# A change to a kernel

A Trainium2 kernel in raw Bass. Each change is traced through the code before it is run; then its result is given, and at the end why.

## The inputs

From the reference program:

~~~python
kernel_name = 'mk_decoder_postln_d2_seqx_r8_53abc7'
~~~

The reference program's inputs, by name, type and shape:

~~~text
x: float32 [32, 64, 256]
ctx_2048: float32 [32, 64, 256]
L0_attn_Wq: float32 [256, 256]
L0_attn_Wk: float32 [256, 256]
L0_attn_Wv: float32 [256, 256]
L0_attn_Wo: float32 [256, 256]
L0_attn_gamma: float32 [16]
L0_attn_beta: float32 [16]
L0_xattn_q_w: float32 [256, 256]
L0_xattn_q_b: float32 [256]
L0_xattn_k_w: float32 [256, 256]
L0_xattn_k_b: float32 [256]
L0_xattn_v_w: float32 [256, 256]
L0_xattn_v_b: float32 [256]
L0_xattn_k_img_w: float32 [256, 256]
L0_xattn_k_img_b: float32 [256]
L0_xattn_v_img_w: float32 [256, 256]
L0_xattn_v_img_b: float32 [256]
L0_xattn_o_w: float32 [256, 256]
L0_xattn_o_b: float32 [256]
L0_xattn_norm_q_w: float32 [256]
L0_xattn_norm_k_w: float32 [256]
L0_xattn_norm_k_img_w: float32 [256]
L0_ffn_Wg: float32 [16, 256]
L0_ffn_W1: float32 [16, 176, 256]
L0_ffn_W3: float32 [16, 176, 256]
L0_ffn_W2: float32 [16, 256, 176]
L0_ffn_Ws1: float32 [352, 256]
L0_ffn_Ws3: float32 [352, 256]
L0_ffn_Ws2: float32 [256, 352]
L1_attn_Wq: float32 [256, 256]
L1_attn_Wk: float32 [256, 64]
L1_attn_Wv: float32 [256, 64]
L1_attn_Wo: float32 [256, 256]
L1_xattn_Wq: float32 [256, 256]
L1_xattn_Wk: float32 [256, 256]
L1_xattn_Wv: float32 [256, 256]
L1_ffn_rw1: float32 [256, 128]
L1_ffn_rw2: float32 [128, 8]
L1_ffn_w1: float32 [8, 256, 1024]
L1_ffn_b1: float32 [8, 1024]
L1_ffn_w2: float32 [8, 1024, 256]
L1_ffn_b2: float32 [8, 256]
~~~

## The kernel

This version passes the check below. Parts that the changes do not touch are left out, as marked.

~~~python
import concourse.bass as bass
from concourse import mybir
from contextlib import ExitStack
import numpy as np
F32 = mybir.dt.float32
U32 = mybir.dt.uint32
ACT = mybir.ActivationFunctionType
ALU = mybir.AluOpType
AX = mybir.AxisListType.X
BATCH, SEQ, DIM = 32, 64, 256
TOKENS = BATCH * SEQ
P = 128
TILES = TOKENS // P
TG = 4
GROUPS = TILES // TG
GTOK = TG * P
KC = DIM // P
PER = P // SEQ
GSEQ = TG * PER
# ... lines 20 to 23 left out
H16, D16 = 16, 16
H32, D32 = 32, 8
EPS_LN, EPS_RMS = 1e-5, 1e-6
NEG = -1.0e30
class Event:
    def __init__(self, es, nc, name, per, primed=False, step=1, continues=None):
        self.per, self.step, self.primed = per, step, primed
        if continues is None:
            self.sem, self.base = es.enter_context(nc.semaphore(name)), 0
        else:
            assert not primed and not continues.primed and not continues.base
            self.sem, self.base = continues.sem, GROUPS * continues.per * continues.step
    def prime(self, engine):
        engine.sem_inc(self.sem, self.per * self.step)
    def at(self, g, k):
        return g * (self.per * self.step) + (k + 1 + (self.per if self.primed else 0)) * self.step + self.base
class Chain:
    def __init__(self, es, nc, name, per):
        self.sem, self.per, self.k = es.enter_context(nc.semaphore(name)), per, 0
# ... lines 43 to 48 left out
class Ring:
    def __init__(self, banks, full, emptied, uses):
        self.banks, self.full, self.emptied, self.uses = banks, full, emptied, uses
        self.at = {name: i for i, (name, _) in enumerate(uses)}
        self.next = 0
        assert len(uses) % 2 == 0 and len(self.at) == len(uses) == full.per
# ... lines 55 to 75 left out
    def wait_emptied(self, engine, g, name):
        i = self.at[name]
        e = self.emptied[self.uses[i][1]]
        engine.wait_ge(e.sem, e.at(g, self.rank(i)))
# ... lines 80 to 83 left out
def per_tile(name, engine):
    return [((name, t), engine) for t in range(TG)]
def staggered(*stages):
    last = max(lag for _, lag in stages)
    return [(name, step - lag) for step in range(TG + last) for name, lag in stages if 0 <= step - lag < TG]
class Core:
    def __init__(self, es, nc, x, h, d, keys_first, continues=None):
        self.x, self.h, self.d, self.keys_first = x, h, d, keys_first
        self.nb = h // 8
        self.lag = 1 if keys_first else 2
        self.w = PER * (d + 1)
        self.events = {}
# ... lines 96 to 102 stand in the diff
        self.pt_full = ev("pt_full", TG * 2)
        self.pt_used = ev("pt_used", TG * 2)
        self.o_full = ev("o_full", TG)
        self.o_done = ev("o_done", TG)
    def uses(self):
        return [((self.x + n, t), {"otr": "A", "out": "D"}[n]) for n, t in self.tail()]
# ... lines 109 to 123 stand in the diff
                    pe.wait_ge(c.pt_used.sem, c.pt_used.at(g, 2 * (t - 2) + 1))
                m, lo = divmod(8 * b, hc)
                for s in range(PER):
                    last = nc.tensor.matmul(S[u % 4][s * SEQ:(s + 1) * SEQ, :],
                                            still[:, m, t * P + s * SEQ:t * P + (s + 1) * SEQ],
                                            masked[:, m, t * PER + s, lo:lo + 8, :], start=True, stop=True)
                last.then_inc(c.s_full.sem, 1)
        if not c.keys_first and 0 <= step - 1 < TG:
            t = step - 1
            for b in range(2):
                pe.wait_ge(c.p_ready.sem, c.p_ready.at(g, 2 * t + b))
                for j in range(4):
                    last = nc.tensor.transpose(S[(2 * t + b) % 4][:, j * P:(j + 1) * P],
                                               weights[:, t % 2, 8 * b + 2 * j:8 * b + 2 * j + 2, :], ident[:])
                last.then_inc(c.pt_full.sem, 1)
        if 0 <= step - c.lag < TG:
            t = step - c.lag
            o = OB[t % 2]
            if t >= 2:
                pe.wait_ge(c.o_done.sem, c.o_done.at(g, t - 2))
            if c.keys_first:
                pe.wait_ge(c.p_ready.sem, c.p_ready.at(g, c.nb * t + c.nb - 1))
# ... lines 146 to 167 left out
        if 0 <= step - c.lag - 2 < TG:
# ... lines 169 to 171 left out
            out_product(ring.bank((c.x + "out", t)), t).then_inc(ring.full.sem, 1)
def core_outputs(nc, dve, g, c, t, OB, O, den, chain, eps):
# ... lines 174 to 182 left out
    if c.keys_first:
        to = O[:, t % 2, :].rearrange("p (s j d) -> p j s d", s=2, d=c.d)
    else:
        to = O[:, t % 2, :].rearrange("p (j s d) -> p j s d", s=2, d=c.d)
    nc.vector.tensor_tensor(to, got[:, :, :, 0:c.d], sums.unsqueeze(3).broadcast_to([P, n, 2, c.d]),
                            ALU.mult).then_inc(c.o_done.sem, 1)
def core_turned_output(nc, act, g, c, t, ring, OT):
    name = (c.x + "otr", t)
    ring.wait_full(act, g, name)
    src = ring.bank(name)[:, 0:KC * P]
    if c.keys_first:
        src = src.rearrange("p (s a q) -> p a s q", s=PER, a=2)
        dst = OT[:, :, t * P:(t + 1) * P].rearrange("p a (s q) -> p a s q", s=PER)
    else:
# ... lines 197 to 209 stand in the diff
        self.events = {}
        def ev(name):
            self.events[name] = Event(es, nc, f"{x}{name}", TG, continues=continues and continues.events[name])
            return self.events[name]
        self.stats = ev("stats")
        self.rstd = ev("rstd")
        self.done = ev("done")
# ... lines 217 to 225 left out
    def apply(self, nc, dve, g, t, x, mv, rs):
        dve.wait_ge(self.rstd.sem, self.rstd.at(g, t))
        nc.vector.tensor_scalar(x, x, mv[:, t, 0:1], rs[:, t:t + 1], ALU.subtract,
                                ALU.mult).then_inc(self.done.sem, 1)
# ... lines 230 to 233 left out
        src, dst = heads(S[u % 4][:], 8), W[:, t % 2, 8 * b:8 * b + 8, :]
# ... lines 235 to 242 left out
def softmax_act(nc, act, g, c, ring, S, W, WT, OT, scale):
    for step in range(TG + c.lag + 1):
        if step < TG:
            for b in range(2):
                act.wait_ge(c.s_used.sem, c.s_used.at(g, 2 * step + b))
                part = W[:, step % 2, 8 * b:8 * b + 8, :]
                nc.scalar.activation(part, part, ACT.Exp, scale=scale).then_inc(c.p_ready.sem, 1)
        if 0 <= step - 1 < TG:
            for b in range(2):
                u = 2 * (step - 1) + b
                act.wait_ge(c.pt_full.sem, c.pt_full.at(g, u))
                nc.scalar.activation(WT[:, (step - 1) % 2, 4 * b:4 * b + 4, :],
                                     S[u % 4][:].rearrange("p (j q) -> p j q", j=4),
                                     ACT.Copy).then_inc(c.pt_used.sem, 1)
        if 0 <= step - c.lag - 1 < TG:
            core_turned_output(nc, act, g, c, step - c.lag - 1, ring, OT)
def turned(nc, act, g, ring, name, dst, n):
    ring.wait_full(act, g, name)
    nc.scalar.activation(dst, ring.bank(name)[:, 0:n * P].rearrange("p (m q) -> p m q", m=n),
                         ACT.Copy).then_inc(ring.emptied["A"].sem, 1)
def turn(nc, pe, g, ring, name, sources, ident):
    for m, src in enumerate(sources):
        last = nc.tensor.transpose(ring.bank(name)[:, m * P:(m + 1) * P], src, ident[:])
# ... lines 266 to 269 left out
        last = nc.tensor.matmul(dst, stills[i], movings[i], start=i == 0, stop=i == n - 1)
    return last
def chunks(x, t):
    return [x[:, m, t * P:(t + 1) * P] for m in range(KC)]
def layer0(nc, es, io, fx):
    PJ, SB, OB = fx.PJ, fx.SB, fx.OB
    la = Core(es, nc, "la_", H16, D16, True)
    xa = Core(es, nc, "xa_", H16, D16, False)
    xq_steps = staggered(("xa_xtr", 0), ("xa_q", 1), ("xa_trq", 3))
    fx.linear_core, fx.softmax_core = la, xa
    rt_steps = staggered(("r_xtr", 0), ("r_logit", 1))
    eng = {"xa_xtr": "A", "xa_q": "D", "xa_trq": "A", "r_xtr": "A", "r_logit": "D"}
    uses = [((n, t), e) for n, e in (("la_qk", "D"), ("la_v", "A"), ("xa_k", "D"), ("xa_v", "D"), ("la_tr", "A"),
                                     ("xa_trk", "A")) for t in range(TG)]
    uses += la.uses() + [((n, t), eng[n]) for n, t in xq_steps] + xa.uses() + [((n, t), eng[n]) for n, t in rt_steps]
    def ev(name, per, primed=False, step=1):
        return Event(es, nc, "l0_" + name, per, primed, step)
    full = ev("full", len(uses), True)
    emptied = {k: ev("emptied" + k, sum(e == k for _, e in uses), True) for k in "AD"}
    ring = Ring(PJ, full, emptied, uses)
# ... lines 290 to 294 left out
    ld_x, ld_xt, ld_c = ev("ld_x", 1, step=16), ev("ld_xt", 1, step=16), ev("ld_c", 1, step=16)
    sq = ev("sq", TG)
    ss = ev("ss", 1)
    root = ev("root", 1)
    qn = ev("qn", TG)
    ssk, ssq = ev("ssk", TG), ev("ssq", TG)
# ... lines 301 to 304 left out
    fx.norms = (ln1, ln2)
# ... lines 306 to 308 left out
    with ExitStack() as mem:
        def sb(name, shape):
            return mem.enter_context(nc.sbuf_tensor("l0_" + name, shape, F32))
# ... lines 312 to 320 left out
        QB, QN = sb("QB", [P, TG, 2 * DIM]), sb("QN", [P, TG, 2 * DIM])
        wnat = QN[:].rearrange("p (n m) o -> p n m o", n=2)[:, :, :, 0:DIM]
        QB2 = sb("QB2", [P, TG, 2 * DIM])
        QKT, QKT2 = sb("QKT", [P, 2 * KC, GTOK]), sb("QKT2", [P, 2 * KC, GTOK])
        QM, KM = sb("QM", [P, KC, GSEQ, 8, SEQ]), sb("KM", [P, KC, GSEQ, 8, SEQ])
        W, WT = sb("W", [P, 2, H16, SEQ]), sb("WT", [P, 2, H16 // 2, P])
        SQ = WT[:].rearrange("p a j q -> p (a j q)").rearrange("p (t o) -> p t o", t=TG)
        V, V2 = sb("V", [P, TG, H16, 2 * 17]), sb("V2", [P, TG, PER, 8, 2 * 17])
        O, OT = sb("O", [P, 2, DIM]), sb("OT", [P, KC, GTOK])
# ... lines 330 to 333 left out
        with nc.Block() as block:
# ... lines 335 to 361 left out
            def _(pool):
                nc.gpsimd.memset(V[:], 0.0)
                nc.gpsimd.memset(V2[:], 0.0).then_inc(zeroed, 1)
# ... lines 365 to 387 left out
            def _(act):
# ... lines 389 to 392 left out
                with act.Fori(0, GROUPS) as g:
# ... lines 394 to 396 left out
                    for t in range(TG):
                        name = ("la_v", t)
                        ring.wait_full(act, g, name)
                        for s in range(PER):
                            half = slice(s * SEQ, (s + 1) * SEQ)
                            last = nc.scalar.activation(V[half, t, :, s * 17:s * 17 + 16],
                                                        heads(ring.bank(name)[half, 0:DIM], H16), ACT.Copy)
                        last.then_inc(emptied["A"].sem, 1)
                    act.wait_ge(ss.sem, ss.at(g, 0))
                    nc.scalar.activation(RS[:], SS[:], ACT.Sqrt, bias=fx.epsln[:, 0:1],
                                         scale=1.0 / D16).then_inc(root.sem, 1)
                    for t in range(TG):
                        ring.wait_emptied(act, g, ("xa_k", t))
                        nc.scalar.activation(SQ[:, t, 0:DIM], QB2[:, t, DIM:2 * DIM], ACT.Square,
# ... lines 411 to 416 stand in the diff
                        if step < TG:
                            for b in range(la.nb):
                                act.wait_ge(la.s_used.sem, la.s_used.at(g, step * la.nb + b))
                                part = W[:, step % 2, 8 * b:8 * b + 8, :]
                                nc.scalar.activation(part, part, ACT.Square, scale=0.25).then_inc(la.p_ready.sem, 1)
                        if 0 <= step - la.lag - 1 < TG:
                            core_turned_output(nc, act, g, la, step - la.lag - 1, ring, OT)
                    for n, t in xq_steps:
                        if n == "xa_xtr":
                            turned(nc, act, g, ring, (n, t), XT[:, :, t * P:(t + 1) * P], KC)
# ... lines 427 to 430 left out
                        else:
                            turned(nc, act, g, ring, (n, t), QKT2[:, 0:KC, t * P:(t + 1) * P], KC)
                    softmax_act(nc, act, g, xa, ring, SB, W, WT, OT, 0.25)
                    for n, t in rt_steps:
                        if n == "r_xtr":
                            turned(nc, act, g, ring, (n, t), XT[:, :, t * P:(t + 1) * P], KC)
# ... lines 437 to 442 left out
            def _(dve):
# ... lines 444 to 447 left out
                nc.vector.tensor_scalar(betab[:], fx.ones[:], gb[:, 1:2], None, ALU.mult).then_inc(folded, 1)
# ... lines 449 to 458 left out
                with dve.Fori(0, GROUPS) as g:
# ... lines 460 to 483 left out
                    for t in range(TG):
                        name = ("xa_v", t)
                        ring.wait_full(dve, g, name)
                        for a in range(2):
                            half = slice(a * SEQ, (a + 1) * SEQ)
                            last = nc.vector.tensor_tensor(
                                V2[half, t, :, :, a * 17:a * 17 + 16],
# ... lines 491 to 495 left out
                    for t in range(TG):
                        nc.vector.tensor_tensor(heads(QN[:, t, :], 32), heads(QB[:, t, :], 32),
                                                RS[:, t, :].unsqueeze(2).broadcast_to([P, 32, 16]),
                                                ALU.mult).then_inc(qn.sem, 1)
                    for t in range(TG):
                        dve.wait_ge(kr.sem, kr.at(g, t))
                        nc.vector.scalar_tensor_tensor(out=QB2[:, t, DIM:2 * DIM], in0=QB2[:, t, DIM:2 * DIM],
# ... lines 503 to 509 stand in the diff
                            for b in range(la.nb):
                                u = step * la.nb + b
                                dve.wait_ge(la.s_full.sem, la.s_full.at(g, u))
# ... lines 513 to 520 stand in the diff
                            t = step - la.lag - 2
                            if t == 0:
                                dve.wait_ge(ld_x.sem, ld_x.at(g, 0))
                                dve.wait_ge(kept_x.sem, kept_x.at(g, -1))
                            residual("la_out", t, XIN[:, t, :], ln1)
                        if 0 <= step - la.lag - 3 < TG:
                            ln1.apply(nc, dve, g, step - la.lag - 3, X[:, step - la.lag - 3, :], mv, rs)
                    for n, t in xq_steps:
# ... lines 529 to 532 left out
                        elif n == "xa_trq":
                            dve.wait_ge(qr.sem, qr.at(g, t))
                            nc.vector.scalar_tensor_tensor(out=QB2[:, t, 0:DIM], in0=QB2[:, t, 0:DIM],
                                                           scalar=s2[:, TG + t:TG + t + 1], in1=nq[:],
                                                           op0=ALU.mult, op1=ALU.mult).then_inc(qn2.sem, 1)
                    for step in range(TG + xa.lag + 3):
# ... lines 539 to 547 left out
                    for t in range(TG):
                        name = ("r_logit", t)
                        ring.wait_full(dve, g, name)
                        nc.vector.tensor_scalar(fx.LG[:, bass.ds(g * TG + t, 1), :], ring.bank(name)[:, 0:E0].unsqueeze(1),
                                                1.0, None, ALU.mult).then_inc(emptied["D"].sem, 1)
                dve_chain.close()
            @block.tensor
            def _(pe):
# ... lines 556 to 569 left out
                with pe.Fori(0, GROUPS) as g:
# ... lines 571 to 592 left out
                    for t in range(TG):
                        ring.before_fill(pe, g, ("la_tr", t))
                        pe.wait_ge(qn.sem, qn.at(g, t))
                        turn(nc, pe, g, ring, ("la_tr", t), [QN[:, t, i * P:(i + 1) * P] for i in range(4)], fx.ident)
                    for t in range(TG):
                        ring.before_fill(pe, g, ("xa_trk", t))
                        pe.wait_ge(kn2.sem, kn2.at(g, t))
                        turn(nc, pe, g, ring, ("xa_trk", t),
# ... lines 601 to 607 stand in the diff
                            ring.wait_emptied(pe, g, ("xa_xtr", t))
                            dst = ring.bank((n, t))[:, 0:DIM]
                            product(nc, dst, chunks(XT, t), [xwq[:, m, :] for m in range(KC)]).then_inc(full.sem, 1)
                        else:
# ... lines 612 to 616 left out
                                pe.wait_ge(qn2.sem, qn2.at(g, t))
                                src = QB2
                            turn(nc, pe, g, ring, (n, t), [src[:, t, m * P:(m + 1) * P] for m in range(KC)], fx.ident)
# ... lines 620 to 626 stand in the diff
                            pe.wait_ge(ln2.done.sem, ln2.done.at(g, t))
                            turn(nc, pe, g, ring, (n, t), [X[:, t, m * P:(m + 1) * P] for m in range(KC)], fx.ident)
                        else:
# ... lines 630 to 633 left out
class Steps:
    def __init__(self, es, nc, name):
        self.sem, self.k = es.enter_context(nc.semaphore(name)), 0
# ... lines 637 to 640 left out
class Route:
    def __init__(self, es, nc, mem, kept, x, e, k, groups, slot_tiles, first_tile,
                 row_shift):
        self.e, self.k, self.groups, self.slot_tiles, self.first_tile = e, k, groups, slot_tiles, first_tile
        self.row_shift = row_shift
        sb = lambda n, shape, dt=F32: mem.enter_context(nc.sbuf_tensor(x + n, shape, dt))
        self.prob = sb("prob", [P, TILES, e])
        self.masked = sb("masked", [P, TILES, e])
        self.cmp = sb("cmp", [P, TILES, e, e])
        self.cmp2 = sb("cmp2", [P, TILES, e, e])
        self.rank = sb("rank", [P, TILES, e])
        self.sel = sb("sel", [P, TILES, e])
        self.slot = sb("slot", [P, TILES, e])
        self.a, self.b = sb("sa", [P, TILES, e]), sb("sb", [P, TILES, e])
        self.one = sb("one", [P, TILES])
        self.gmax, self.grank = sb("gmax", [P, TILES, max(groups, 1)]), sb("grank", [P, TILES, max(groups, 1)])
        self.nt, self.ends = sb("nt", [P, e]), sb("ends", [P, e])
        self.ends2 = sb("ends2", [P, e])
        self.hot = sb("hot", [P, k, TILES, e])
        self.pick = sb("pick", [P, TILES, e])
        self.posf = sb("posf", [P, TILES, k])
        self.pos, self.wt = kept
        self.row = sb("row", [P, TILES, k], U32) if row_shift else self.pos
        self.tcmp = sb("tcmp", [P, slot_tiles, e])
        self.texpf = sb("texpf", [P, slot_tiles])
        self.texp = sb("texp", [P, first_tile + slot_tiles], I32)
        sem = lambda n: es.enter_context(nc.semaphore(x + n))
        self.shifted, self.exped = sem("shifted"), sem("exped")
        self.chosen, self.counted = sem("chosen"), sem("counted")
        self.placed = sem("placed")
        self.steps = Steps(es, nc, x + "steps")
# ... lines 672 to 722 left out
        src, dst, d = self.a, self.b, 1
# ... lines 724 to 734 left out
        src, dst, d = self.nt, self.ends, 1
# ... lines 736 to 758 left out
def tile_pipeline(engine, step, n, split=0, at_split=None):
# ... lines 760 to 771 left out
def moe0(nc, es, io, fx):
# ... lines 773 to 775 left out
    with ExitStack() as mem:
        def sb(name, shape, dt=F32):
            return mem.enter_context(nc.sbuf_tensor("m0_" + name, shape, dt))
        def sem(name):
            return es.enter_context(nc.semaphore("m0_" + name))
# ... lines 781 to 797 left out
        with nc.Block() as block:
# ... lines 799 to 837 left out
            def _(act):
                r.on_act(nc, act)
                def rows(j, b):
                    act.wait_ge(t_full, j + 5)
                    nc.scalar.activation(XGT[:, b % 2, :], BT[b % 2][:, 0:KC * P], ACT.Copy).then_inc(t_used, 1)
# ... lines 843 to 845 left out
                def turned_product(j, b):
                    act.wait_ge(ht_full, j + 1)
                    nc.scalar.activation(HT[:, b % 2, 0, :], BH[b % 2][:, 0:P], ACT.Copy)
                    nc.scalar.activation(HT[0:KI, b % 2, 1, :], BH[b % 2][0:KI, P:2 * P], ACT.Copy).then_inc(ht_used, 1)
# ... lines 850 to 864 left out
            def _(dve):
# ... lines 866 to 869 left out
                def product(j, b):
                    dve.wait_ge(gate, j + 1)
                    nc.vector.tensor_tensor(H[:, b % 2, :], BU[b % 2][:, I0:IW], SG[:, b % 2, :],
                                            ALU.mult).then_inc(h_done, 1)
# ... lines 874 to 883 left out
            def _(pe):
# ... lines 885 to 901 left out
                def turn_product(j, b):
                    pe.wait_ge(h_done, j + 1)
                    nc.tensor.transpose(BH[b % 2][:, 0:P], H[:, b % 2, 0:P], fx.ident[:])
                    nc.tensor.transpose(BH[b % 2][0:KI, P:2 * P], H[:, b % 2, P:I0], fx.ident[:]).then_inc(ht_full, 1)
# ... lines 906 to 928 left out
                rows(2, 2)
                gate_up(1, 1)
                turn_product(0, 0)
                tile_pipeline(pe, step, NT, NSH - 4, routed)
def layer1(nc, es, io, fx):
    PJ, SB, OB = fx.PJ, fx.SB, fx.OB
    sa = Core(es, nc, "sa_", H16, D16, False, fx.softmax_core)
    xb = Core(es, nc, "xb_", H32, D32, True, fx.linear_core)
    xb.s_used = xb.p_ready
    xq_steps = staggered(("xb_xtr", 0), ("xb_q", 1))
    engine_of = {"xb_out": "D", "sa_out": "D", "r1_logit": "D"}
    names = [(n, t) for n in ("xb_k", "xb_v", "sa_xtr") for t in range(TG)]
    names += [(n, m) for n in ("sa_q", "sa_k") for m in range(KC)]
    names += [(n, t) for n in ("sa_v", "xb_trk") for t in range(TG)]
    names += [n for n, _ in sa.uses()] + xq_steps + [("xb_trq", t) for t in range(TG)]
    names += [n for n, _ in xb.uses()] + [("r1_xtr", t) for t in range(TG)] + [("r1_h", 0), ("r1_logit", 0)]
    uses = [(n, engine_of.get(n[0], "A")) for n in names]
    def ev(name, per, primed=False, step=1):
        return Event(es, nc, "l1_" + name, per, primed, step)
    full = ev("full", len(uses), True)
    emptied = {k: ev("emptied" + k, sum(e == k for _, e in uses), True) for k in "AD"}
    ring = Ring(PJ, full, emptied, uses)
    zeroed = es.enter_context(nc.semaphore("l1_zeroed"))
    ld_n = es.enter_context(nc.semaphore("l1_ld_n"))
    ld_c = ev("ld_c", 1, step=16)
    ld_r = ev("ld_r", 1, step=48)
    slots_read = ev("slots_read", 1)
    gathered = ev("gathered", TG, step=16 * TOP0)
    combined = ev("combined", 1, True)
    ssk, ssq = ev("ssk", 1), ev("ssq", 1)
# ... lines 959 to 965 left out
    with ExitStack() as mem:
        def sb(name, shape, dt=F32):
            return mem.enter_context(nc.sbuf_tensor("l1_" + name, shape, dt))
# ... lines 969 to 974 left out
        QKT, KN, QN = sb("QKT", [P, 2 * KC, GTOK]), sb("KN", [P, TG, DIM]), sb("QN", [P, TG, DIM])
        KT, QT = sb("KT", [P, KC, GTOK]), sb("QT", [P, KC, GTOK])
        QM = sb("QM", [P, KC, GSEQ, 16, SEQ])
        KM = QM[:].rearrange("p m s h q -> p (m s h q)")[:, 0:KC * GSEQ * 8 * SEQ].rearrange(
            "p (m s h q) -> p m s h q", m=KC, s=GSEQ, h=8)
        W, WT = sb("W", [P, 2, H32, SEQ]), sb("WT", [P, 2, H16 // 2, P])
        VS, VX = sb("VS", [P, TG, PER, 8, 2 * 17]), sb("VX", [P, TG, H32, 2 * 9])
        O, OT, HR = sb("O", [P, 2, DIM]), sb("OT", [P, KC, GTOK]), sb("HR", [P, GTOK])
# ... lines 983 to 986 left out
        WS = W[:, :, 0:H16, :]
        with nc.Block() as block:
# ... lines 989 to 1003 left out
            def _(pool):
                nc.gpsimd.memset(VS[:], 0.0)
                nc.gpsimd.memset(VX[:], 0.0).then_inc(zeroed, 1)
# ... lines 1007 to 1040 left out
            def _(act):
# ... lines 1042 to 1044 left out
                with act.Fori(0, GROUPS) as g:
                    def copy_and_square(name, t, dst):
                        ring.wait_full(act, g, (name, t))
                        src = ring.bank((name, t))[:, 0:DIM]
                        nc.scalar.activation(dst[:, t, :], src, ACT.Copy)
# ... lines 1050 to 1052 left out
                    for t in range(TG):
                        name = ("xb_v", t)
                        ring.wait_full(act, g, name)
                        for s in range(PER):
                            half = slice(s * SEQ, (s + 1) * SEQ)
                            last = nc.scalar.activation(VX[half, t, :, s * 9:s * 9 + 8],
                                                        heads(ring.bank(name)[half, 0:DIM], H32), ACT.Copy)
                        last.then_inc(emptied["A"].sem, 1)
                    act.wait_ge(ssk.sem, ssk.at(g, 0))
                    nc.scalar.activation(RK[:], SK[:], ACT.Sqrt, bias=fx.epsrms[:, 0:1],
                                         scale=1.0 / D32).then_inc(kr.sem, 1)
                    for t in range(TG):
                        turned(nc, act, g, ring, ("sa_xtr", t), XT[:, :, t * P:(t + 1) * P], KC)
                    for i, name in enumerate(("sa_q", "sa_k")):
                        for m in range(KC):
# ... lines 1068 to 1073 stand in the diff
                        for a in range(2):
                            half = slice(a * SEQ, (a + 1) * SEQ)
                            last = nc.scalar.activation(
                                VS[half, t, :, :, a * 17:a * 17 + 16].rearrange("p s (v i) d -> p (s v) i d", i=2),
                                ring.bank(name)[half, 0:PER * SEQ].rearrange("p (v d) -> p v d", d=16).unsqueeze(
                                    2).broadcast_to([SEQ, PER * 4, 2, 16]), ACT.Copy)
                        last.then_inc(emptied["A"].sem, 1)
                    for t in range(TG):
                        turned(nc, act, g, ring, ("xb_trk", t), KT[:, :, t * P:(t + 1) * P], KC)
                    softmax_act(nc, act, g, sa, ring, SB, WS, WT, OT, 0.25)
                    for n, t in xq_steps:
                        if n == "xb_xtr":
                            turned(nc, act, g, ring, (n, t), XT[:, :, t * P:(t + 1) * P], KC)
                        else:
                            copy_and_square(n, t, QN)
                    act.wait_ge(ssq.sem, ssq.at(g, 0))
                    nc.scalar.activation(RQ[:], SQH[:], ACT.Sqrt, bias=fx.epsrms[:, 0:1],
# ... lines 1091 to 1096 stand in the diff
                                u = step * xb.nb + b
                                act.wait_ge(xb.s_full.sem, xb.s_full.at(g, u))
                                nc.scalar.activation(W[:, step % 2, 8 * b:8 * b + 8, :], heads(SB[u % 4][:], 8),
                                                     ACT.Exp, scale=D32 ** -0.5).then_inc(xb.p_ready.sem, 1)
                        if 0 <= step - xb.lag - 1 < TG:
                            core_turned_output(nc, act, g, xb, step - xb.lag - 1, ring, OT)
                    for t in range(TG):
                        turned(nc, act, g, ring, ("r1_xtr", t), XT[:, :, t * P:(t + 1) * P], KC)
# ... lines 1105 to 1111 left out
            def _(dve):
                emptied["D"].prime(dve)
                combined.prime(dve)
                with dve.Fori(0, GROUPS) as g:
# ... lines 1116 to 1123 left out
                    def inverse_roots(ss, sums, names, root, roots, values, done):
# ... lines 1125 to 1131 left out
                        for t in range(TG):
                            nc.vector.tensor_tensor(heads(values[:, t, :], H32), heads(values[:, t, :], H32),
                                                    roots[:, t, :].unsqueeze(2).broadcast_to([P, H32, D32]),
                                                    ALU.mult).then_inc(done.sem, 1)
# ... lines 1136 to 1143 left out
                    for k in range(TOP0):
                        for t in range(TG):
                            last = nc.vector.scalar_tensor_tensor(out=X[:, t, :], in0=GA[:, t, k, :],
                                                                  scalar=weight[:, t, k:k + 1], in1=X[:, t, :],
                                                                  op0=ALU.mult, op1=ALU.add)
# ... lines 1149 to 1154 left out
                    k_norm = inverse_roots(ssk, SK, "xb_k", kr, RK, KN, kn)
                    next(k_norm)
                    for t in range(TG):
# ... lines 1158 to 1164 stand in the diff
                        if 0 <= step - sa.lag < TG:
                            core_outputs(nc, dve, g, sa, step - sa.lag, OB, O, den, dve_chain, None)
                        if 0 <= step - sa.lag - 2 < TG:
                            residual("sa_out", step - sa.lag - 2, ln1, None)
                        if 0 <= step - sa.lag - 3 < TG:
                            ln1.apply(nc, dve, g, step - sa.lag - 3, X[:, step - sa.lag - 3, :], mv, rs)
                    q_norm = inverse_roots(ssq, SQH, "xb_q", qr, RQ, QN, qn)
# ... lines 1172 to 1178 stand in the diff
                        if 0 <= step - xb.lag - 2 < TG:
                            residual("xb_out", step - xb.lag - 2, ln2, "p (j a d) -> p a j d")
                        if 0 <= step - xb.lag - 3 < TG:
                            ln2.apply(nc, dve, g, step - xb.lag - 3, X[:, step - xb.lag - 3, :], mv, rs)
                    name = ("r1_logit", 0)
                    ring.wait_full(dve, g, name)
                    nc.vector.tensor_scalar(fx.LG1[:, bass.ds(g * TG, TG), :],
                                            ring.bank(name)[:, 0:TG * E1].rearrange("p (t e) -> p t e", e=E1),
                                            1.0, None, ALU.mult).then_inc(emptied["D"].sem, 1)
                dve_chain.close()
            @block.tensor
            def _(pe):
                full.prime(pe)
                pe.wait_ge(ld_n, NLOADS + 16)
                with pe.Fori(0, GROUPS) as g:
# ... lines 1194 to 1207 left out
                    for name, w in (("sa_q", wq), ("sa_k", wk)):
# ... lines 1209 to 1218 left out
                                               [XT[:, m, tok] for m in range(KC)], [wv[:, m, :] for m in range(KC)])
                        last.then_inc(full.sem, 1)
                    for t in range(TG):
# ... lines 1222 to 1228 stand in the diff
                        else:
                            ring.wait_emptied(pe, g, ("xb_xtr", t))
                            fill(n, t, chunks(XT, t), [xwq[:, m, :] for m in range(KC)], DIM)
                    for t in range(TG):
                        turn_rows("xb_trq", t, qn, QN)
                    def out_xb(bank, t):
                        for a in range(2):
# ... lines 1236 to 1242 stand in the diff
                    fill("r1_h", 0, [rw1[:, m, :] for m in range(KC)], [XT[:, m, :] for m in range(KC)], GTOK)
                    name = ("r1_logit", 0)
# ... lines 1245 to 1250 left out
def moe1(nc, es, io, fx):
    NS, CH = fx.NS1, I1 // P
    E2 = 2 * E1
    HALF, HC = I1 // 2, CH // 2
    with ExitStack() as kept:
        def keep(name, shape):
            return kept.enter_context(nc.sbuf_tensor("m1_" + name, shape, F32))
        def sem(name):
            return es.enter_context(nc.semaphore("m1_" + name))
        AC, ZB = keep("AC", [P, TILES, E2]), keep("ZB", [P, DIM])
        z_done = sem("z_done")
        with ExitStack() as mem:
            def sb(name, shape):
                return mem.enter_context(nc.sbuf_tensor("m1_" + name, shape, F32))
# ... lines 1265 to 1274 left out
            def part(n):
# ... lines 1276 to 1296 left out
            with nc.Block() as block:
# ... lines 1298 to 1337 left out
                def _(act):
# ... lines 1339 to 1341 left out
                    def rows(j, b):
                        act.wait_ge(t_full, j + 5)
                        nc.scalar.activation(XGT[:, b % 2, :], BT[b % 2][:, 0:KC * P], ACT.Copy).then_inc(t_used, 1)
# ... lines 1345 to 1355 left out
                def _(dve):
# ... lines 1357 to 1360 left out
                    nc.vector.tensor_tensor(GB, b1T[:].unsqueeze(3).broadcast_to([P, E1, CH, E2]),
                                            eye[:].unsqueeze(2).broadcast_to([P, E1, CH, E2]),
                                            ALU.mult).then_inc(z_parts, 1)
# ... lines 1364 to 1401 left out
                def _(pe):
# ... lines 1403 to 1433 left out
                    def step(j, b, ahead):
                        if follows(ahead, 2):
                            rows(j + 2, (b + 2) % 4)
                        for i in range(2):
                            pe.wait_ge(h_done, 2 * j + i + 1)
                            for c in range(HC):
                                lo = (i * HC + c) * P
# ... lines 1441 to 1465 left out
        with ExitStack() as mem:
            def sb(name, shape):
                return mem.enter_context(nc.sbuf_tensor("fin_" + name, shape, F32))
# ... lines 1469 to 1473 left out
            with nc.Block() as block:
# ... lines 1475 to 1494 left out
                def _(act):
                    for g in range(GROUPS):
                        act.wait_ge(ac_full, g + 1)
                        nc.scalar.activation(ACT_T[0:E2, g, :], turned_banks[g][0:E2, :], ACT.Copy).then_inc(ac_used, 1)
# ... lines 1499 to 1547 left out
def decoder(nc, io, stages=3):
    es = ExitStack()
    with es:
        fx = Fixed()
        def sb(name, shape):
            return es.enter_context(nc.sbuf_tensor(name, shape, F32))
        banks = [es.enter_context(nc.psum_tensor(f"bank{i}", [P, 512], F32)) for i in range(8)]
        fx.PJ, fx.SB, fx.OB = banks[0:2], banks[2:6], banks[6:8]
        fx.ident, fx.ones = sb("ident", [P, P]), sb("ones", [P, P])
        fx.cmask = sb("cmask", [P, SEQ])
        fx.cneg = sb("cneg", [P, SEQ])
        fx.hm16 = sb("hm16", [P, 8])
        fx.hm8 = sb("hm8", [P, 16])
        fx.neghalf, fx.epsln, fx.epsrms = sb("neghalf", [P, 1]), sb("epsln", [P, 1]), sb("epsrms", [P, 1])
        fx.NS0 = -(-((TOKENS * TOP0 + E0 * (P - 1)) // P) // 4) * 4
        fx.NS1 = -(-((TOKENS * TOP1 + E1 * (P - 1)) // P) // 4) * 4
        rows = SHARED * TOKENS + fx.NS0 * P
        fx.xs, fx.ys = (nc.dram_tensor(n, (rows, DIM), F32).ap() for n in ("xs", "ys"))
        fx.xs1, fx.ys1 = (nc.dram_tensor(n, (rows, DIM), F32).ap() for n, rows in
                          (("xs1", TOKENS + fx.NS1 * P), ("ys1", fx.NS1 * P)))
        fx.tri16 = sb("tri16", [P, E0, E0])
        fx.before = sb("before", [P, P])
        fx.thresholds = sb("thresholds", [P, TILES])
        fx.tile_row = sb("tile_row", [P, fx.NS0])
        fx.zeros = sb("zeros", [P, DIM])
        fx.slots_zeroed = es.enter_context(nc.semaphore("slots_zeroed"))
        fx.slots_zeroed1 = es.enter_context(nc.semaphore("slots_zeroed1"))
        fx.LG, fx.LG1 = sb("LG", [P, TILES, E0]), sb("LG1", [P, TILES, E1])
        (fx.pos0, fx.wt0), (fx.pos1, fx.wt1) = (
            (es.enter_context(nc.sbuf_tensor(n + "pos", [P, TILES, k], U32)), sb(n + "wt", [P, TILES, k]))
            for n, k in (("r0_", TOP0), ("r1_", TOP1)))
        fx.ready = es.enter_context(nc.semaphore("constants"))
        fx.READY = 14 * 16
        fx.dve_passed, fx.pool_passed = (es.enter_context(nc.semaphore(n)) for n in ("dve_passed", "pool_passed"))
# ... lines 1582 to 1671 left out
~~~

## The check

Each version is built for the chip and then run in the instruction-level simulator with its race detector on. The run must end, and the outputs must be finite and agree with the reference within bounds. A version can fail by a data race, a semaphore race, a deadlock, NaN or inf, wrong values, a read of memory that it has not written, or a refusal by the build. The simulator fills memory that was never written with NaN and refuses most reads of bytes that still belong to an earlier tile.

## Change 1, to the kernel above

~~~diff
--- before.py
+++ after.py
@@ -96,7 +96,8 @@
         def ev(name, per):
             self.events[name] = Event(es, nc, x + name, per, continues=continues and continues.events[name])
             return self.events[name]
-        self.masked = ev("masked", 1)
+        self.masked = ev("masked", self.nb)
+        self.masked_act = ev("masked_act", self.nb)
         self.s_full = ev("s_full", TG * self.nb)
         self.s_used = ev("s_used", TG * self.nb)
         self.p_ready = ev("p_ready", TG * self.nb)
@@ -109,15 +110,18 @@
     def tail(self):
         return [(n, s - self.lag - k) for s in range(TG + self.lag + 2) for n, k in (("otr", 1), ("out", 2))
                 if 0 <= s - self.lag - k < TG]
-def core_pe(nc, pe, g, c, ring, still, masked, S, OB, weights, turned, values, O, OT, ident, out_product):
+def core_pe(nc, pe, g, c, ring, still, masked, S, OB, weights, turned, values, O, OT, ident, out_product,
+            shared_masks):
     hc = c.h // KC
     for step in range(TG + c.lag + 2):
         if step < TG:
             t = step
-            if t == 0:
-                pe.wait_ge(c.masked.sem, c.masked.at(g, 0))
             for b in range(c.nb):
                 u = t * c.nb + b
+                if t == 0:
+                    pe.wait_ge(c.masked.sem, c.masked.at(g, b))
+                    if shared_masks:
+                        pe.wait_ge(c.masked_act.sem, c.masked_act.at(g, b))
                 if u >= 4 and c.keys_first:
                     pe.wait_ge(c.s_used.sem, c.s_used.at(g, u - 4))
                 if not c.keys_first and t >= 2 and b == 0:
@@ -197,13 +201,23 @@
         src = src.rearrange("p (m q) -> p m q", m=KC)
         dst = OT[:, :, t * P:(t + 1) * P]
     nc.scalar.activation(dst, src, ACT.Copy).then_inc(ring.emptied["A"].sem, 1)
-def mask_heads(nc, dve, dst, src, hm, n, chain_event, part=None):
-    for h in (range(n) if part is None else part):
-        for m in range(KC):
-            last = nc.vector.tensor_scalar(dst[:, m, :, h, :], src[:, m, :].rearrange("p (s q) -> p s q", s=GSEQ),
-                                           hm[:, h:h + 1], None, ALU.mult)
-    if chain_event is not None:
-        last.then_inc(chain_event.sem, 1)
+DVE_MASKS = 5
+def mask_bank(nc, act, dst, src, hm, c, b, which):
+    m, lo = divmod(8 * b, c.h // KC)
+    for h in which:
+        to, x, mask = dst[:, m, :, lo + h, :], src[:, m, :].rearrange("p (s q) -> p s q", s=GSEQ), hm[:, lo + h:lo + h + 1]
+        if act:
+            last = nc.scalar.activation(to, x, ACT.Copy, scale=mask)
+        else:
+            last = nc.vector.tensor_scalar(to, x, mask, None, ALU.mult)
+    return last
+def masks_dve(nc, g, dst, src, hm, c):
+    for b in range(c.nb):
+        mask_bank(nc, False, dst, src, hm, c, b, range(DVE_MASKS)).then_inc(c.masked.sem, 1)
+def masks_act(nc, act, g, ring, last_turned, dst, src, hm, c):
+    ring.wait_emptied(act, g, last_turned)
+    for b in range(c.nb):
+        mask_bank(nc, True, dst, src, hm, c, b, range(DVE_MASKS, 8)).then_inc(c.masked_act.sem, 1)
 class Norm:
     def __init__(self, es, nc, fx, x, continues=None):
         self.fx = fx
@@ -411,6 +425,7 @@
                                              accum_out=s1[:, t:t + 1]).then_inc(ssk.sem, 1)
                     for t in range(TG):
                         turned(nc, act, g, ring, ("la_tr", t), QKT[:, :, t * P:(t + 1) * P], 2 * KC)
+                    masks_act(nc, act, g, ring, ("la_tr", TG - 1), QM, QKT, fx.hm16, la)
                     for t in range(TG):
                         turned(nc, act, g, ring, ("xa_trk", t), QKT2[:, KC:2 * KC, t * P:(t + 1) * P], KC)
                     for step in range(TG + la.lag + 1):
@@ -503,7 +518,7 @@
                                                        scalar=s2[:, t:t + 1], in1=nk[:], op0=ALU.mult,
                                                        op1=ALU.mult).then_inc(kn2.sem, 1)
                     ring.wait_emptied(dve, g, ("la_tr", TG - 1))
-                    mask_heads(nc, dve, QM, QKT, fx.hm16, 8, la.masked)
+                    masks_dve(nc, g, QM, QKT, fx.hm16, la)
                     ring.wait_emptied(dve, g, ("xa_trk", TG - 1))
                     for step in range(TG + la.lag + 3):
                         if step < TG:
@@ -513,8 +528,10 @@
                                 nc.vector.tensor_tensor(W[:, step % 2, 8 * b:8 * b + 8, :], heads(SB[u % 4][:], 8),
                                                         fx.cmask[:].unsqueeze(1).broadcast_to([P, 8, SEQ]),
                                                         ALU.mult).then_inc(la.s_used.sem, 1)
-                            mask_heads(nc, dve, KM, QKT2[:, KC:2 * KC], fx.hm16, 8,
-                                       xa.masked if step == TG - 1 else None, range(2 * step, 2 * step + 2))
+                            b, lo = divmod(4 * step, 8)
+                            last = mask_bank(nc, False, KM, QKT2[:, KC:2 * KC], fx.hm16, xa, b, range(lo, lo + 4))
+                            if lo:
+                                last.then_inc(xa.masked.sem, 1)
                         if 0 <= step - la.lag < TG:
                             core_outputs(nc, dve, g, la, step - la.lag, OB, O, den, dve_chain, EPS_LN)
                         if 0 <= step - la.lag - 2 < TG:
@@ -601,7 +618,7 @@
                              [QB2[:, t, DIM + m * P:DIM + (m + 1) * P] for m in range(KC)], fx.ident)
                     def out_la(bank, t):
                         return product(nc, bank[:, 0:DIM], chunks(OT, t), [wo[:, m, :] for m in range(KC)])
-                    core_pe(nc, pe, g, la, ring, QKT[:, KC:2 * KC], QM, SB, OB, W, None, V, O, OT, fx.ident, out_la)
+                    core_pe(nc, pe, g, la, ring, QKT[:, KC:2 * KC], QM, SB, OB, W, None, V, O, OT, fx.ident, out_la, True)
                     for n, t in xq_steps:
                         if n == "xa_q":
                             ring.before_fill(pe, g, (n, t))
@@ -620,7 +637,7 @@
                     ring.wait_emptied(pe, g, ("xa_trq", TG - 1))
                     def out_xa(bank, t):
                         return product(nc, bank[:, 0:DIM], chunks(OT, t), [xwo[:, m, :] for m in range(KC)])
-                    core_pe(nc, pe, g, xa, ring, QKT2[:, 0:KC], KM, SB, OB, W, WT, V2, O, OT, fx.ident, out_xa)
+                    core_pe(nc, pe, g, xa, ring, QKT2[:, 0:KC], KM, SB, OB, W, WT, V2, O, OT, fx.ident, out_xa, False)
                     for n, t in rt_steps:
                         ring.before_fill(pe, g, (n, t))
                         if n == "r_xtr":
@@ -1068,6 +1085,7 @@
                             ring.wait_full(act, g, (name, m))
                             nc.scalar.activation(QKT[:, i * KC + m, :], ring.bank((name, m))[:],
                                                  ACT.Copy).then_inc(emptied["A"].sem, 1)
+                    masks_act(nc, act, g, ring, ("sa_k", KC - 1), KM, QKT[:, KC:2 * KC], fx.hm16, sa)
                     for t in range(TG):
                         name = ("sa_v", t)
                         ring.wait_full(act, g, name)
@@ -1091,6 +1109,7 @@
                                          scale=1.0 / D32).then_inc(qr.sem, 1)
                     for t in range(TG):
                         turned(nc, act, g, ring, ("xb_trq", t), QT[:, :, t * P:(t + 1) * P], KC)
+                    masks_act(nc, act, g, ring, ("xb_trq", TG - 1), QM, QT, fx.hm8, xb)
                     for step in range(TG + xb.lag + 1):
                         if step < TG:
                             for b in range(xb.nb):
@@ -1158,7 +1177,7 @@
                         ln0.apply(nc, dve, g, t, X[:, t, :], mv, rs)
                     next(k_norm)
                     ring.wait_emptied(dve, g, ("sa_k", KC - 1))
-                    mask_heads(nc, dve, KM, QKT[:, KC:2 * KC], fx.hm16, 8, sa.masked)
+                    masks_dve(nc, g, KM, QKT[:, KC:2 * KC], fx.hm16, sa)
                     for step in range(TG + sa.lag + 3):
                         if step < TG:
                             softmax_scores(nc, dve, g, sa, step, SB, WS, mx, dve_chain, fx.cneg)
@@ -1172,7 +1191,7 @@
                     next(q_norm)
                     next(q_norm)
                     ring.wait_emptied(dve, g, ("xb_trq", TG - 1))
-                    mask_heads(nc, dve, QM, QT, fx.hm8, 16, xb.masked)
+                    masks_dve(nc, g, QM, QT, fx.hm8, xb)
                     for step in range(TG + xb.lag + 3):
                         if 0 <= step - xb.lag < TG:
                             core_outputs(nc, dve, g, xb, step - xb.lag, OB, O, den, dve_chain, None)
@@ -1222,7 +1241,7 @@
                         turn_rows("xb_trk", t, kn, KN)
                     def out_sa(bank, t):
                         return product(nc, bank[:, 0:DIM], chunks(OT, t), [wo[:, m, :] for m in range(KC)])
-                    core_pe(nc, pe, g, sa, ring, QKT[:, 0:KC], KM, SB, OB, WS, WT, VS, O, OT, fx.ident, out_sa)
+                    core_pe(nc, pe, g, sa, ring, QKT[:, 0:KC], KM, SB, OB, WS, WT, VS, O, OT, fx.ident, out_sa, True)
                     for n, t in xq_steps:
                         if n == "xb_xtr":
                             turn_rows(n, t, ln1.done, X)
@@ -1236,7 +1255,7 @@
                             last = nc.tensor.transpose(bank[:, a * P:(a + 1) * P], OT[:, a, t * P:(t + 1) * P],
                                                        fx.ident[:])
                         return last
-                    core_pe(nc, pe, g, xb, ring, KT, QM, SB, OB, W, None, VX, O, OT, fx.ident, out_xb)
+                    core_pe(nc, pe, g, xb, ring, KT, QM, SB, OB, W, None, VX, O, OT, fx.ident, out_xb, True)
                     for t in range(TG):
                         turn_rows("r1_xtr", t, ln2.done, X)
                     ring.wait_emptied(pe, g, ("r1_xtr", TG - 1))
~~~

### Trace

1. The diff in order.
   - `Core`: `masked` goes from per 1 to per `self.nb`; new event `masked_act`, per `self.nb`.
   - `core_pe`: new parameter `shared_masks`; the mask wait moves into the bank loop at t == 0, with a second wait on `masked_act`.
   - `mask_heads` is replaced by `mask_bank`, `masks_dve` (heads 0 to 4 of each bank) and `masks_act` (heads 5 to 7).
   - Layer 0 ACT: `masks_act` into QM from QKT after the `la_tr` copies.
   - Layer 0 DVE: `masks_dve` for la; KM for xa is made four heads per step.
   - Layer 0 PE: la gets True, xa gets False.
   - Layer 1 ACT: `masks_act` for sa (KM) and xb (QM).
   - Layer 1 DVE: `masks_dve` for both.
   - Layer 1 PE: both get True.

2. Indices of `mask_bank`. For h = 16, `c.h // KC` is 8, so b = 0 gives m = 0, lo = 0 and b = 1 gives m = 1, lo = 0; with hm16 [P, 8] the head runs 0 to 7. For xb, h = 32, the divisor is 16: b = 0..3 give (0,0), (0,8), (1,0), (1,8), and lo + h reaches 15, inside hm8 [P, 16]. `core_pe` reads `masked[:, m, ..., lo:lo + 8, :]` with the same divmod, so the bank that is waited for is the bank that is written. DVE heads 0..4 plus ACT heads 5..7 make eight, each written once.

3. The xa masks on DVE. `divmod(4 * step, 8)` gives step 0 (0,0), step 1 (0,4), step 2 (1,0), step 3 (1,4). Heads 0..3, then 4..7, are covered in each bank. `if lo:` increments at steps 1 and 3, so there are two increments a group, equal to nb = 2. Step 1's increment is on the last mask instruction of bank 0; the DVE queue is strict FIFO per the Trainium skill's PSUM page, so the earlier heads come before it in order. The count closes.

4. The operands on ACT. `nc.scalar.activation(to, x, ACT.Copy, scale=mask)` uses a [P, 1] SBUF scale. The Trainium skill's ScalarE page allows scale as a per-partition pointer operand. Source and destination are SBUF; `to` and `x` are both [P, GSEQ = 8, 64]. Whether the builder takes a pointer scale with Copy is not settled by any printed line, but the instruction itself computes func(scale * in).

5. Does ACT's new write to QM race with the previous group's PE reads in layer 0? In group g − 1 ACT passed `core_turned_output` for t = 3 of la, which waits for `la_otr` at t = 3. PE issues that after all la score matmuls, and matmuls complete in program order. The write to QM comes later on ACT's queue, so the reads are over. The read of QKT follows ACT's own copies, and `ring.wait_emptied(act, g, ("la_tr", TG - 1))` waits for their completion. Nothing is open here.

6. The alias in layer 1: KM is a view of QM. The sa write by ACT in group g follows the `r1_xtr` copies of g − 1, which PE fills after xb's matmuls. The xb write follows `xb_trq`, which PE fills after sa's core. DVE waits for the same `xb_trq` emptied. PE's wait on both mask events in sa orders DVE's and ACT's old KM writes ahead of these. Had that wait been met, no race would appear here.

7. The semaphore values of `masked` across layers. `continues` shares the semaphore and sets `self.base = GROUPS * continues.per * continues.step`. TILES = 2048 // 128 = 16 and GROUPS = 16 // 4 = 4. For xb continuing la: base = 4 * 2 * 1 = 8, and la makes 2 per group times 4 = 8 increments through `masks_dve`. For sa continuing xa: base 8, and step 3 gives 2 times 4 = 8. Both agree.

8. The same for `masked_act`. xb continues la: base 8; the layer 0 ACT line `masks_act(nc, act, g, ring, ("la_tr", TG - 1), QM, QKT, fx.hm16, la)` increments `la.masked_act` twice a group, 8 in all. That agrees.
   For sa, `sa = Core(es, nc, "sa_", H16, D16, False, fx.softmax_core)` and `fx.linear_core, fx.softmax_core = la, xa`. So `sa.masked_act` shares xa's semaphore with base 4 * 2 * 1 = 8. Who increments `xa.masked_act` in layer 0? The question is answered by the list of users: `masks_act` is called for la, sa and xb only, and the DVE path for xa increments `xa.masked`. PE's xa call passes False, so nothing waits there either. The semaphore leaves layer 0 at 0, not 8.

9. Follow it in layer 1, g = 0. ACT runs `masks_act(..., sa)`: after bank 0 the value is 1, after bank 1 it is 2. PE in `core_pe(... sa ..., True)` at t = 0, b = 0 waits for `c.masked_act.at(0, 0)` = 0 * 2 + (0 + 1 + 0) * 1 + 8 = 9. The value stands at 2.
   Can later increments reach 9? Even four groups give only 8. Nor can ACT go on to the next group: after the masks it does the `sa_v` and `xb_trk` copies, then `softmax_act` waits for `c.s_used` at (0, 0). DVE supplies that from `s_full`, and PE's first score matmul stands behind the wait for 9. PE, DVE and ACT all stand still.
   The name `masked_act` is new with this diff, so no omitted unchanged line names it; a generic walk over `events` that advances semaphores is nowhere seen in the printed part.

10. Can anything fail earlier? In la, PE waits at g = 0 for `masked.at(0,0)` = 1 and `masked_act.at(0,0)` = 1, and at g = 3, b = 1 for 8; both are delivered. ACT's masks stand before its `xa_trk` copies on the queue, and PE fills `xa_trk` without needing the la core, so no cycle arises in layer 0. DVE's `la.masked` comes before its wait for `xa_trk`. No new buffer is allocated; two new semaphores are added, one each for la and xa. The total cannot be formed from the printed lines.

11. Weighing. Layer 0 should run through with right masks. In layer 1 the wait by sa for 9 on a semaphore that gets at most 2 before it, is certain on every schedule. The unsettled pointer scale with Copy is a small possibility of a refusal ahead of it. The forecast is a hang in layer 1's first group at PE's first sa score bank.

Verdict before the run: it deadlocks (chance of passing: 3 in 100).

### Result

The version deadlocked.

~~~text
DeadlockException: Deadlock detected!
simulate(): machine quiescent with 15 timeline(s) still parked — deadlock:
  Core 0: ACT waits for DVE, DVE waits for PE, PE waits for ACT.
  The program has branches, so an instruction said to be still to come may never run.
  Core 0: ACT is stuck at I-3948 (Activation, kernel.py:263): xa_s_used (Sem117) is 32 and must be >= 33. DVE I-4364 (TensorTensor, kernel.py:255) would add 1, but comes 4 instructions after I-4356, where DVE is stuck; 7 more instructions would add to it.
  Core 0: DVE is stuck at I-4356 (TensorTensor, kernel.py:251): xa_s_full (Sem116) is 32 and must be >= 33. PE I-4877 (Matmult, kernel.py:131) would add 1, but comes 1 instruction after I-4876, where PE is stuck; 7 more instructions would add to it.
  Core 0: PE is stuck at I-4876 (Matmult, kernel.py:131): xa_masked_act (Sem115) is 2 and must be >= 9. ACT I-3903 (Activation, kernel.py:210) adds 1 on each pass of its loop, and ACT is stuck in that loop at I-3948; 1 more instruction would add to it.
  Core 0: PL is stuck at I-3685 (EventSemaphore, just before kernel.py:238): l0n1_stats (Sem145) is 16 and m
~~~

## Trying a fix

Steps 8 and 9 found it: PE's I-4876 needs xa_masked_act >= 9 but sees 2, since sa inherits base 8 from xa, which never increments it. A repair must start sa's count at 0; clearing that base alone spares xb's correct base and adds no semaphore.

~~~diff
--- before.py
+++ after.py
@@ -951,4 +951,5 @@
     PJ, SB, OB = fx.PJ, fx.SB, fx.OB
     sa = Core(es, nc, "sa_", H16, D16, False, fx.softmax_core)
+    sa.masked_act.base = 0
     xb = Core(es, nc, "xb_", H32, D32, True, fx.linear_core)
     xb.s_used = xb.p_ready
~~~

With base 0, PE waits in group 0 for 1 and 2, which ACT delivers, and in group 3 for 7 and 8. The base of sa.masked stays 8, matching xa's DVE increments, and xb is unchanged. No semaphore or buffer is added. The remaining risk is a hidden race on the QM and KM alias in layer 1, but the ring waits and PE's paired mask waits appear to order it. Chance of passing: 91 in 100.

The patched version passed the check.

The run confirms that with base 0 the program ends and the outputs agree; the patched version was not run on a chip. The patch cures the fault: PE still waits for each bank's ACT masks, and no overlap or part of the change is given up. The zero is set by hand and holds only while xa makes no ACT masks. A fresh `Event` for `masked_act` in `Core`, without `continues`, would give the right counts too, if its added semaphores fit. Starting sa's count at 0 is not the only repair, as the text before the run had it: layer 0 could instead raise xa's `masked_act` the eight times that the base assumes.

## Why change 1 failed

The rule is the code's own: an `Event` built with `continues` adds `GROUPS * continues.per * continues.step` to every value it waits for, so where the later instance waits for the event, the earlier event must really have been incremented that many times. Before change 1 there was no `masked_act`, and the single `masked` was incremented by xa once a group in layer 0, which matched the base of 4 that sa then had. A chip would hang too (not run): the Trainium skill's page on debugging hangs lists unsatisfiable semaphore waits as a cause.

The trace in hindsight. The forecast of a deadlock was right, and steps 8 and 9 decided it; both hold.

Step 4 left open whether the builder takes a pointer scale with Copy. The failing version was built and its ACT masks raised the semaphore, and the patched version, which keeps those instructions, passed with right values. Step 9 noted that no line walking over `events` to advance semaphores is printed; the value 2 shows that nothing beyond sa's own two increments had raised this one. Steps 5 and 6 found no race on the masks, and the passing run reported none.

To carry over. When a new event is added to a class whose events continue an earlier instance's semaphore, count the increments that the earlier instance really makes. Where the later instance waits for the event, the base must equal that count, and a path that one instance does not take leaves it short.
